# Slot attention with GRU updates and mixture-of-experts feed-forward

A Trainium2 kernel in raw Bass, and a series of changes to it. Each change is traced through the code, then its result is given.

The kernel runs 32 batches as four sets of `PAIR` = 8, each with `ITERS` = 3 rounds of slot attention and GRU gates, then a routed feed-forward over 8 experts. The SP loads data, the PE does matmuls and transposes into PSUM, the ACT does table functions and the high float16 halves, the Pool does roots and scaling, and the DVE does reductions, low halves and mixing. Mostly while one set is in its feed-forward part, the context of the next set is loaded into a ring of `RAW` = 3 `ctx_raw` slots, squared, scaled and split into `ctx_rows`. Counting semaphores order everything: `nth(i, per, n)` is the count after `n` steps of set `i`, and `Chain` makes an engine wait for its own preceding instruction.

## The inputs

The reference program's inputs, by name, type and shape:

~~~text
x: float32 [32, 56, 128]
ctx_1024: float32 [32, 1500, 128]
L0_xattn_Wq: float32 [128, 128]
L0_xattn_Wk: float32 [128, 128]
L0_xattn_Wv: float32 [128, 128]
L0_xattn_gru_wih: float32 [384, 128]
L0_xattn_gru_whh: float32 [384, 128]
L0_xattn_gru_bih: float32 [384]
L0_xattn_gru_bhh: float32 [384]
L0_xattn_slot_norm_w: float32 [128]
L0_xattn_input_norm_w: float32 [128]
L0_ffn_router_w: float32 [8, 128]
L0_ffn_w1: float32 [8, 512, 128]
L0_ffn_w2: float32 [8, 128, 512]
~~~

## The kernel

This version passes the check below. Parts that the changes do not touch are left out, as marked.

~~~python
from contextlib import ExitStack
import numpy as np
import concourse.bass as bass
from concourse import mybir
from concourse.alu_op_type import AluOpType as ALU
ACT = mybir.ActivationFunctionType
F32, F16 = mybir.dt.float32, mybir.dt.float16
AX_X = mybir.AxisListType.X
BATCH, SLOTS, D = 32, 56, 128
TOKENS = 1500
TP = 125
TPE = TP + 1
CHUNKS = TOKENS // TP
HALF = CHUNKS // 2
HI, LO = 0, 1
ITERS = 3
PAIR = 8
NPAIR = BATCH // PAIR
GROUP = 2
NG = PAIR // GROUP
GW = GROUP * SLOTS
PW = PAIR * SLOTS
ROWS = 2 * SLOTS
RT = PW // ROWS
STEPS = ITERS * PAIR
GSTEPS = ITERS * NG
RAW = 3
BANK = 512
TILE_TURNS = 2 * BANK // D
CTILES = 2 * CHUNKS // TILE_TURNS
EXPERTS, HIDDEN = 8, 512
HC = HIDDEN // D
CH = EXPERTS * HC
DOWN_LAG = CTILES
HRING = 4
PADW = PW + D - ROWS
WTILES = EXPERTS
SCALE = float(D) ** -0.5
CTX_UP, QK_UP, ATTN_UP, W_UP = 64.0, 64.0, 2.0 ** 15, 64.0
EPS_RMS, EPS_ATTN, EPS_LN = 1e-6, 1e-6, 1e-5
DMA = 16
XDMA_ROWS = 112
def slot_attention_moe(nc, x, ctx, wq, wk, wv, wih, whh, bih, bhh, slot_w, input_w, router, w1, w2, out):
    with ExitStack() as stack:
        def sb(name, shape, dt=F32):
            return stack.enter_context(nc.sbuf_tensor(name, shape, dt))
        def psum(name, shape):
            return stack.enter_context(nc.psum_tensor(name, shape, F32))
        def sem(name):
            return stack.enter_context(nc.semaphore(name))
# ... lines 51 to 80 left out
        row_rstd = sb("row_rstd", [ROWS, RT])
        ycols = sb("ycols", [128, PW])
        ycols16 = sb("ycols16", [128, 2, PW], F16)
        hidden = sb("hidden", [128, HRING, 2, PADW], F16)
        w1_t = sb("w1_t", [128, 2, EXPERTS, HIDDEN], F16)
        w2_t = sb("w2_t", [128, 2, EXPERTS, HIDDEN], F16)
        router_raw = sb("router_raw", [EXPERTS, D])
        router_t = sb("router_t", [128, EXPERTS])
        early = soft[:, :, :, :].rearrange("p r c k -> p (r c k)")
        stage = early[:, 0:2 * HC * D].rearrange("p (s c d) -> p s c d", s=2, c=HC)
        gru_raw = early[:, 2 * HC * D:2 * HC * D + 6 * D].rearrange("p (g d) -> p g d", d=D)
        wih_t = early[:, 2 * HC * D + 6 * D:2 * HC * D + 9 * D]
        wq_sb = sb("wq_sb", [128, D])
        wk_sb = sb("wk_sb", [128, D])
        wv_sb = sb("wv_sb", [128, D])
        wx_t = sb("wx_t", [128, 3 * D])
        wh_t = sb("wh_t", [128, 3 * D])
        wqk = sb("wqk", [128, D])
        vec_raw = sb("vec_raw", [8, D])
# ... lines 100 to 121 left out
        rs_m = sb("rs_m", [ROWS, RT])
        mix = sb("mix", [ROWS, RT, EXPERTS])
        score_ps = psum("score_ps", [128, 4, 512])
        upd_ps = psum("upd_ps", [128, 2, 512])
        gru_ps = psum("gru_ps", [128, 2, 512])
        Q_COLS, QT_COLS, SSQ_COL = slice(0, D), slice(D, D + GW), slice(D + GW, D + GW + 1)
        consts_ready = sem("consts_ready")
        wq_loaded, wk_loaded, wv_loaded = sem("wq_loaded"), sem("wk_loaded"), sem("wv_loaded")
        vec_loaded, gruw_loaded, router_loaded = sem("vec_loaded"), sem("gruw_loaded"), sem("router_loaded")
        stage_loaded = [sem("stage_loaded0"), sem("stage_loaded1")]
        ctx_loaded = [sem(f"ctx_loaded{r}") for r in range(RAW)]
        x_loaded, out_stored = sem("x_loaded"), sem("out_stored")
        setup_mm, setup_copied = sem("setup_mm"), sem("setup_copied")
        wtile_turned, wtile_copied = sem("wtile_turned"), sem("wtile_copied")
        squared, ssq_ready, ctx_scaled = sem("squared"), sem("ssq_ready"), sem("ctx_scaled")
        rows_hi_ready, rows_ready, ctx_turned = sem("rows_hi_ready"), sem("rows_ready"), sem("ctx_turned")
        cols_turned = [sem(f"cols_turned{b}") for b in range(PAIR)]
        cols_by_dve, cols_by_act = sem("cols_by_dve"), sem("cols_by_act")
        scores_ready, max_ready, shift_ready = sem("scores_ready"), sem("max_ready"), sem("shift_ready")
# ... lines 141 to 163 left out
        LN_PER = 3
        LNT_PER = 2 * RT
        assert NG == RT and GW == ROWS
        def ln_tile(t):
            return RT + t + 1
        def tile_done_at(n):
            t, rest = divmod(n - LAG - GROUP - 1, GROUP)
            t -= GSTEPS - NG
            return t if 0 <= t < RT and rest == 0 else None
        def nth(i, per, n):
            return i * per + n
        def wait(eng, semaphore, value):
            eng.wait_ge(semaphore, value)
        def wait_reuse(eng, semaphore, i, per, n):
            if n >= 1:
                eng.wait_ge(semaphore, nth(i, per, n))
        class Chain:
            def __init__(self, eng, semaphore):
                self.eng, self.semaphore, self.base, self.count = eng, semaphore, 0, 0
            def enter(self, base):
                self.base, self.count = base, 0
            def link(self, ins):
                self.count += 1
                ins.then_inc(self.semaphore, 1)
                self.eng.wait_ge(self.semaphore, self.base + self.count)
        PRODUCTS = ((HI, HI), (HI, LO), (LO, HI))
        LAST = GSTEPS - 1
        FIRST_TILES = (RT - 1) * ROWS
        def gate_bank(gs):
            return score_ps[:, 0] if gs == LAST else gru_ps[:, 0]
        LAG = 3
        PREP = PAIR + 2
        EARLY = 2
        QUERIES_AT, TURN_Q_AT = 5 * HC + 1, 6 * HC + 3
        def early_at(n):
            b, rest = divmod(n - STEPS, GROUP)
            return b if 0 <= b < EARLY and rest == 0 else None
        ROUNDS = STEPS + LAG + 1
        def gates_at(n):
            gs, rest = divmod(n - LAG - 1, GROUP)
            return gs if 0 <= gs < GSTEPS and rest == 0 else None
        def slots_at(n):
            return gates_at(n - 1)
        def queries_at(n):
            m, rest = divmod(n + 2, GROUP)
            return m if rest == 0 and NG <= m < GSTEPS else None
        def up_home(n):
            return (score_ps if n % 4 < 2 else upd_ps)[:, n % 2, 0:PW]
        def cand_home(gs):
            return upd_ps[:, gs % 2, 2 * GW:3 * GW]
        def z_cand_home(gs):
            return upd_ps[:, gs % 2, 3 * GW:4 * GW]
        def squares(b):
            return ctx_cols[0:TP, b].rearrange("p h c d -> p (h c d)").bitcast(F32)\
                .rearrange("p (c d) -> p c d", c=CHUNKS)
        def cols_tile(b, t):
            flat = ctx_cols[:, b].rearrange("p h c d -> p (h c d)").bitcast(F32)
            return flat[:, t * BANK:(t + 1) * BANK]
        def raw_uses(b):
            return len(range(b % RAW, PAIR, RAW))
        def batch_of(i, b):
            return i * PAIR + b
        block = stack.enter_context(nc.Block())
        @block.sync
        def _(sp):
            def load_ctx(j, b):
                r = b % RAW
                src = ctx[batch_of(j, b):batch_of(j, b) + 1].rearrange("o (p c) d -> p (o c) d", c=CHUNKS)
                if b >= RAW:
                    wait(sp, rows_ready, nth(j, PAIR, b - RAW + 1))
                elif j > 0:
                    wait(sp, rows_ready, nth(j, PAIR, b + RAW * (raw_uses(b) - 1) + 1 - PAIR))
                sp.dma_start(ctx_raw[0:XDMA_ROWS, r], src[0:XDMA_ROWS]).then_inc(ctx_loaded[r], DMA)
                sp.dma_start(ctx_raw[XDMA_ROWS:TP, r], src[XDMA_ROWS:TP]).then_inc(ctx_loaded[r], DMA)
            def turn_ctx(j, b):
                wait(sp, rows_ready, nth(j, PAIR, b + 1))
                sp.dma_start(ctx_cols[:, b].rearrange("p h c d -> p (h c) d"),
                             ctx_rows[:, b].rearrange("p h c d -> p (h c d)"), transpose=True)\
                    .then_inc(cols_turned[b], DMA)
            def rows_of(t, j):
                return t[j * PAIR:(j + 1) * PAIR].rearrange("(t b) k d -> (b k) t d", b=2)
            load_ctx(0, 0)
            sp.dma_start(x_in[:], rows_of(x, 0)).then_inc(x_loaded, DMA)
            sp.dma_start(wq_sb[:], wq).then_inc(wq_loaded, DMA)
            sp.dma_start(wk_sb[:], wk).then_inc(wk_loaded, DMA)
            sp.dma_start(vec_raw[0:3, :], bih.rearrange("(g d) -> g d", d=D)).then_inc(vec_loaded, DMA)
            sp.dma_start(vec_raw[3:6, :], bhh.rearrange("(g d) -> g d", d=D)).then_inc(vec_loaded, DMA)
            sp.dma_start(vec_raw[6:7, :], slot_w.rearrange("(g d) -> g d", d=D)).then_inc(vec_loaded, DMA)
            sp.dma_start(vec_raw[7:8, :], input_w.rearrange("(g d) -> g d", d=D)).then_inc(vec_loaded, DMA)
            sp.dma_start(wv_sb[:], wv).then_inc(wv_loaded, DMA)
            sp.dma_start(gru_raw[:, 0:3, :], wih.rearrange("(g p) d -> p g d", p=128)).then_inc(gruw_loaded, DMA)
            sp.dma_start(gru_raw[:, 3:6, :], whh.rearrange("(g p) d -> p g d", p=128)).then_inc(gruw_loaded, DMA)
            sp.dma_start(router_raw[:], router).then_inc(router_loaded, DMA)
            load_ctx(0, 1)
            load_ctx(0, 2)
            zeros = hidden[0:128 - TP, :, :, :].rearrange("p r h w -> p (r h w)")[:, 0:2 * CHUNKS * D]
            sp.wait_ge(zeros_ready, 1)
            sp.dma_start(ctx_rows[TP:128].rearrange("p b h c d -> p b (h c d)"),
                         zeros.unsqueeze(1).to_broadcast([128 - TP, PAIR, 2 * CHUNKS * D])).then_inc(pads_filled, DMA)
            def load_weights(t):
                if t >= 2:
                    sp.wait_ge(wtile_turned, t - 1)
                if t < WTILES:
                    src = w1[t].rearrange("(c p) d -> p c d", p=128)
                else:
                    src = w2[t - WTILES].rearrange("d (c p) -> d c p", p=128)
                sp.dma_start(stage[:, t % 2], src).then_inc(stage_loaded[t % 2], DMA)
            load_weights(0)
            load_weights(1)
            for k in range(1, PAIR):
                if k + RAW - 1 < PAIR:
                    load_ctx(0, k + RAW - 1)
                load_weights(2 * k)
                load_weights(2 * k + 1)
            def body(i, more):
                if more:
                    for b in range(RAW):
                        load_ctx(i + 1, b)
                    wait(sp, x1_ready, nth(i, RT, RT))
                    sp.dma_start(x_in[:], rows_of(x, i + 1)).then_inc(x_loaded, DMA)
                    for b in range(PAIR):
                        if b + RAW < PAIR:
                            load_ctx(i + 1, b + RAW)
                        turn_ctx(i + 1, b)
                wait(sp, mixed, nth(i, EXPERTS, EXPERTS))
                sp.dma_start(rows_of(out, i), acc[:]).then_inc(out_stored, DMA)
            sp.wait_ge(pads_filled, DMA)
            for i in range(NPAIR):
                body(i, i < NPAIR - 1)
            sp.wait_ge(out_stored, DMA * (NPAIR + 1))
        @block.tensor
        def _(pe):
            def turn_ctx(j, b, t):
                n = CTILES * b + t
                if t == 0:
                    wait(pe, rows_ready, nth(j, PAIR, b + 1))
                if t == 2:
                    wait_reuse(pe, cols_by_dve, j, PAIR, b + 1)
                else:
                    wait_reuse(pe, cols_by_act, j, 2 * PAIR, 2 * (b - 1) + t + 1)
                bank = upd_ps[:, n % 2, :].bitcast(F16)
                for k in range(TILE_TURNS):
                    part, c = divmod(TILE_TURNS * t + k, CHUNKS)
                    mm = pe.transpose(bank[:, k * D:(k + 1) * D], ctx_rows[:, b, part, c, :], ident16[:, :])
                mm.then_inc(ctx_turned, 1)
            def turn_normed(n):
                wait(pe, normed_ready, n)
                for t in range(RT):
                    mm = pe.transpose(gru_ps[:, 1, t * ROWS:(t + 1) * ROWS], normed[:, t, :],
                                      ident[0:ROWS, 0:ROWS])
                mm.then_inc(normed_turned, RT)
            def turn_slots(i, t):
                wait(pe, h_ready, nth(i, GSTEPS, GSTEPS - NG + t + 1))
                wait_reuse(pe, x1_ready, i, RT, t)
                pe.transpose(gru_ps[0:ROWS, 1, t * D:(t + 1) * D], h[:, t, :], ident[:, :]).then_inc(h_turned, 1)
            def turn_ffn_input(i, t):
                if t == 0:
                    wait(pe, shift_ready, nth(i, STEPS, STEPS))
                wait(pe, normed_ready, nth(i, LNT_PER, ln_tile(t)))
                home = score_ps[:, 2, 0:ROWS] if t == RT - 1 else score_ps[:, 3, t * ROWS:(t + 1) * ROWS]
                pe.transpose(home, normed[:, t, :], ident[0:ROWS, 0:ROWS]).then_inc(normed_turned, 1)
            def queries(i, m):
                g = m % NG
# ... lines 327 to 342 left out
            def turn_q(i, m):
                wait(pe, q_ready, nth(i, GSTEPS, m + 1))
                pe.transpose(gru_ps[:, 1, QT_COLS], q_rows[:, :], ident[0:GW, 0:GW]).then_inc(q_turned, 1)
# ... lines 346 to 392 left out
            GATE_COLS = [slice(k * GW, (k + 1) * GW) for k in range(4)]
# ... lines 394 to 413 left out
            def up(i, n):
                e, c = divmod(n, HC)
                wait_reuse(pe, hid_ready, i, CH, n - 3)
                for k, (wp, yp) in enumerate(PRODUCTS):
                    mm = pe.matmul(up_home(n), w1_t[:, wp, e, c * D:(c + 1) * D], ycols16[:, yp, :],
                                   start=(k == 0), stop=(k == 2))
                mm.then_inc(up_ready, 1)
            def down(i, n):
                e, c = divmod(n, HC)
# ... lines 423 to 425 left out
                for t in range(RT):
                    for k, (hp, wp) in enumerate(PRODUCTS):
                        mm = pe.matmul(score_ps[:, 2 + e % 2, t * D:(t + 1) * D],
                                       hidden[:, n % HRING, hp, t * ROWS:t * ROWS + D],
                                       w2_t[:, wp, e, c * D:(c + 1) * D], start=(c == 0 and t == 0 and k == 0),
                                       stop=(c == HC - 1 and k == 2), skip_group_check=True)
                mm.then_inc(down_ready, 1)
            pe.wait_ge(consts_ready, 1)
            pe.wait_ge(vec_loaded, 4 * DMA)
            pe.transpose(gru_ps[:, 0, 0:8], vec_raw[:, :], ident[0:8, 0:8]).then_inc(setup_mm, 1)
            pe.wait_ge(wq_loaded, DMA)
            pe.wait_ge(wk_loaded, DMA)
            pe.matmul(score_ps[:, 0, 0:D], wq_sb[:, :], wk_sb[:, :], start=True, stop=True).then_inc(setup_mm, 1)
            turn_normed(RT)
            pe.wait_ge(gruw_loaded, 2 * DMA)
            for side in range(2):
                for g in range(3):
                    mm = pe.transpose(score_ps[:, 1 + side, g * D:(g + 1) * D], gru_raw[:, 3 * side + g, :], ident[:, :])
                mm.then_inc(setup_mm, 1)
            pe.wait_ge(router_loaded, DMA)
            pe.transpose(score_ps[:, 3, 0:EXPERTS], router_raw[:, :], ident[0:EXPERTS, 0:EXPERTS]).then_inc(setup_mm, 1)
            pe.wait_ge(wv_loaded, DMA)
            pe.wait_ge(setup_copied, 5)
            pe.matmul(score_ps[:, 0, 0:3 * D], wv_sb[:, :], wih_t[:, :], start=True, stop=True).then_inc(setup_mm, 1)
            pe.wait_ge(setup_copied, 6)
            pe.wait_ge(pads_filled, DMA)
            for k in range(1, PREP):
                if 0 <= k - 2 < PAIR:
                    turn_ctx(0, k - 2, 2)
                for t in (2 * k - 2, 2 * k - 1):
                    if t < 2 * WTILES:
                        pe.wait_ge(stage_loaded[t % 2], DMA * (t // 2 + 1))
                        if t >= 4:
                            pe.wait_ge(wtile_copied, t - 3)
                        for c in range(HC):
                            mm = pe.transpose(score_ps[:, t % 4, c * D:(c + 1) * D], stage[:, t % 2, c, :], ident[:, :])
                        mm.then_inc(wtile_turned, 1)
                if k - 1 < PAIR:
                    turn_ctx(0, k - 1, 0)
                    turn_ctx(0, k - 1, 1)
                if k == 3:
                    first_queries(0)
                if k == 6:
                    turn_first_q(0)
            pe.wait_ge(wtile_copied, 2 * WTILES)
            scores(0, 0)
            def body(i, more):
# ... lines 473 to 497 left out
                turn_slots(i, 1)
                update_lo(i, STEPS - 1)
                gates_of_updates(i, LAST - 1)
                gates_of_updates(i, LAST)
                turn_ffn_input(i, 0)
                turn_slots(i, 2)
                turn_slots(i, 3)
                turn_ffn_input(i, 1)
                turn_ffn_input(i, 2)
                for t in range(RT):
                    if t == 0:
                        wait(pe, cols_ready, nth(i, LN_PER, 2))
                    if t == RT - 1:
                        turn_ffn_input(i, RT - 1)
                        wait(pe, cols_ready, nth(i, LN_PER, 3))
                    mm = pe.matmul(gru_ps[0:ROWS, 0, t * EXPERTS:(t + 1) * EXPERTS],
                                   ycols[:, t * ROWS:(t + 1) * ROWS], router_t[:, :], start=True, stop=True)
                mm.then_inc(logits_ready, 1)
                if i == 0:
                    pe.wait_ge(wtile_copied, 2 * WTILES)
                wait(pe, y_split, nth(i, 2, 2))
                for n in range(CH + DOWN_LAG):
                    if n < CH:
                        up(i, n)
                    if n >= DOWN_LAG:
                        down(i, n - DOWN_LAG)
                    if more and n == 4 * HC + 2:
                        turn_normed(nth(i + 1, LNT_PER, RT))
                    if more and n == QUERIES_AT:
                        first_queries(i + 1)
# ... lines 528 to 534 left out
        EXP_TANH = "exp_and_others"
        @block.scalar
        def _(act):
            def square_ctx(j, b):
                wait(act, ctx_loaded[b % RAW], nth(j, 2 * DMA * raw_uses(b), 2 * DMA * (b // RAW + 1)))
                nc.scalar.activation(squares(b), ctx_raw[0:TP, b % RAW], ACT.Square, scale=1.0 / CTX_UP)\
                    .then_inc(squared, 1)
            def rows_hi(j, b):
                wait(act, ctx_scaled, nth(j, PAIR, b + 1))
                nc.scalar.copy(ctx_rows[0:TP, b, HI], ctx_raw[0:TP, b % RAW]).then_inc(rows_hi_ready, 1)
            def copy_turned(j, b, t):
                wait(act, ctx_turned, nth(j, CTILES * PAIR, CTILES * b + t + 1))
                nc.scalar.copy(cols_tile(b, t), upd_ps[:, (CTILES * b + t) % 2, :]).then_inc(cols_by_act, 1)
            def copy_cols(dst, bank, n):
                wait(act, normed_turned, n)
                nc.scalar.copy(dst, bank[:, 0:PW]).then_inc(cols_ready, 1)
            def square_h(i, m):
                wait(act, h_ready, nth(i, GSTEPS, m - NG + 1))
                wait_reuse(act, q_mm, i, GSTEPS, m)
                nc.scalar.activation(h_sq[:, :], h[:, m % NG, :], ACT.Square).then_inc(h_squared, 1)
            def sum_of_squares(i, m):
                wait(act, q_mm, nth(i, GSTEPS, m + 1))
                nc.scalar.activation(h_ms[:, :], gru_ps[0:GW, 1, SSQ_COL], ACT.Identity, bias=h_eps[:, :], scale=1.0)\
                    .then_inc(h_ms_ready, 1)
            def scale_q(i, m):
                wait(act, h_rstd_ready, nth(i, GSTEPS, m + 1))
                nc.scalar.activation(q_rows[:, :], gru_ps[0:GW, 1, Q_COLS], ACT.Copy, scale=h_rstd[:, :])\
                    .then_inc(q_ready, 1)
            def qk_hi(i, m):
                wait(act, q_turned, nth(i, GSTEPS, m + 1))
                nc.scalar.activation(qk[:, m % NG, HI, :], gru_ps[:, 1, QT_COLS], ACT.Copy, scale=key_scale[:, :])\
                    .then_inc(qk_hi_ready, 1)
            def first_square_h(i):
                nc.scalar.activation(ycols[:, :], hflat, ACT.Square).then_inc(h_squared, NG)
# ... lines 569 to 578 left out
            def first_qk_hi(i):
                wait(act, q_turned, nth(i, GSTEPS, NG))
                nc.scalar.activation(qk[:, :, HI, :], gru_ps[:, 0, 0:PW].rearrange("p (g w) -> p g w", g=NG), ACT.Copy,
                                     scale=key_scale[:, :]).then_inc(qk_hi_ready, NG)
# ... lines 583 to 587 left out
            for k in range(1, PREP):
# ... lines 589 to 594 left out
                for t in (2 * k - 2, 2 * k - 1):
                    if t < 2 * WTILES:
                        act.wait_ge(wtile_turned, t + 1)
                        w = w1_t if t < WTILES else w2_t
                        nc.scalar.mul(w[:, HI, t % WTILES, :], score_ps[:, t % 4, :], W_UP).then_inc(wtile_hi, 1)
                if k - 1 < PAIR:
                    copy_turned(0, k - 1, 1)
                if k == 2:
                    wait(act, cols_ready, nth(0, LN_PER, 1))
                    first_square_h(0)
                if k == 3:
                    first_sum_of_squares(0)
                if k == 5:
                    scale_first_q(0)
                if k == 6:
                    first_qk_hi(0)
            def gate_tanh(i, gs):
                wait(act, gates_mm, nth(i, GSTEPS, gs + 1))
                wait_reuse(act, z_ready, i, GSTEPS, gs)
                for part in range(2):
                    nc.scalar.activation(gates[:, part * GW:(part + 1) * GW],
                                         gate_bank(gs)[:, part * GW:(part + 1) * GW], ACT.Tanh,
                                         bias=half_rz[:, part:part + 1], scale=0.5).then_inc(gates_tanh, 1)
            def gate_of_state(i, gs):
                wait(act, gates_tanh, nth(i, 2 * GSTEPS, 2 * gs + 2))
                wait_reuse(act, h_ready, i, GSTEPS, gs - 1)
                nc.scalar.activation(z_gate[:, gs % 2, :], gates[:, GW:2 * GW], ACT.Identity, bias=half_col[:, :],
                                     scale=0.5).then_inc(z_ready, 1)
            def candidate(i, gs):
                wait(act, npre_ready, nth(i, GSTEPS, gs + 1))
                nc.scalar.activation(cand_home(gs), npre[:, :], ACT.Tanh, bias=vec[:, 2:3]).then_inc(cand_ready, 1)
# ... lines 626 to 641 left out
            def body(i, more):
# ... lines 643 to 671 left out
                attn_hi(i, STEPS - 1)
                if more:
                    square_ctx(i + 1, 1)
                gate_tanh(i, LAST - 1)
                gate_of_state(i, LAST - 1)
                candidate(i, LAST - 1)
                gate_tanh(i, LAST)
                gate_of_state(i, LAST)
                candidate(i, LAST)
                for n, (cols, bank) in enumerate(((slice(0, FIRST_TILES), score_ps[:, 3, 0:FIRST_TILES]),
                                                  (slice(FIRST_TILES, PW), score_ps[:, 2, 0:ROWS]))):
                    wait(act, normed_turned, nth(i, LNT_PER, ln_tile(RT - 2 + n)))
                    nc.scalar.copy(ycols[:, cols], bank).then_inc(cols_ready, 1)
                    nc.scalar.copy(ycols16[:, HI, cols], bank).then_inc(y_hi_ready, 1)
                wait(act, router_shift, nth(i, 1, 1))
                nc.scalar.activation(rs_e[:], rs_z[:], ACT.Exp).then_inc(router_exp, 1)
                act.preload_act_table(ACT.Gelu)
                def hid_hi(n):
                    wait(act, gelu_ready, nth(i, CH, n + 1))
                    wait_reuse(act, down_ready, i, CH, n - HRING + 1)
                    nc.scalar.copy(hidden[:, n % HRING, HI, 0:PW], up_home(n)).then_inc(hid_hi_ready, 1)
                for n in range(CH):
                    wait(act, up_ready, nth(i, CH, n + 1))
                    nc.scalar.activation(up_home(n), up_home(n), ACT.Gelu, scale=1.0 / W_UP).then_inc(gelu_ready, 1)
                    if n >= 1:
                        hid_hi(n - 1)
                    e, c = divmod(n, HC)
                    if more:
                        if c == 3 and EARLY <= e + 2 < PAIR:
                            square_ctx(i + 1, e + 2)
                        if n == 2:
                            rows_hi(i + 1, 0)
                        if e >= 1 and c == 0:
                            rows_hi(i + 1, e)
                        if n == 4 * HC + 3:
                            copy_cols(hflat, gru_ps[:, 1], nth(i + 1, LNT_PER, RT))
                        if n == QUERIES_AT - 1:
                            wait(act, cols_ready, nth(i + 1, LN_PER, 1))
                            first_square_h(i + 1)
                        if n == QUERIES_AT + 1:
                            first_sum_of_squares(i + 1)
                        if n == TURN_Q_AT - 1:
                            scale_first_q(i + 1)
# ... lines 715 to 722 left out
        def _(pool):
            chain = Chain(pool, pool_order)
            CTX_LINKS, LN_LINKS = 2, 1
            PRO = 4 + CTX_LINKS * PAIR + LN_LINKS
            PER = CTX_LINKS * PAIR + LN_LINKS + LN_LINKS * RT
            def root_ctx(j, b):
                r = b % 2
                wait(pool, ssq_ready, nth(j, PAIR, b + 1))
                chain.link(nc.gpsimd.tensor_tensor(ctx_ms[0:TP, r], ssq[0:TP, r], ssq_eps[0:TP, :], ALU.add))
                chain.link(nc.gpsimd.tensor_tensor(ctx_rstd[0:TP, r], ctx_ms[0:TP, r], mhalf[0:TP, :], ALU.pow))
            def multiply_ctx(b):
                rows = ctx_raw[0:TP, b % RAW]
                nc.gpsimd.tensor_tensor(rows, rows, ctx_rstd[0:TP, b % 2].unsqueeze(2).to_broadcast([TP, CHUNKS, D]),
                                        ALU.mult).then_inc(ctx_scaled, 1)
            def scale_ctx(j, b):
                root_ctx(j, b)
                multiply_ctx(b)
            def rstd_rows(n):
                wait(pool, var_ready, n)
                chain.link(nc.gpsimd.tensor_tensor(row_var[:, :], mv[:, :, 1], var_eps[:, :], ALU.add))
                nc.gpsimd.tensor_tensor(row_rstd[:, :], row_var[:, :], mhalf[0:ROWS, 0:RT], ALU.pow)\
                    .then_inc(rstd_ready, RT)
            def rstd_tile(i, t):
                wait(pool, var_ready, nth(i, LNT_PER, ln_tile(t)))
                chain.link(nc.gpsimd.tensor_tensor(row_var[:, t:t + 1], mv[:, t, 1:2], var_eps[:, 0:1], ALU.add))
                nc.gpsimd.tensor_tensor(row_rstd[:, t:t + 1], row_var[:, t:t + 1], mhalf[0:ROWS, 0:1], ALU.pow)\
                    .then_inc(rstd_ready, 1)
            def rstd_h(i, m):
                wait(pool, h_ms_ready, nth(i, GSTEPS, m + 1))
                nc.gpsimd.tensor_tensor(h_rstd[:, :], h_ms[:, :], mhalf[0:GW, 0:1], ALU.pow).then_inc(h_rstd_ready, 1)
            def first_rstd_h(i):
                wait(pool, h_ms_ready, nth(i, GSTEPS, NG))
                nc.gpsimd.tensor_tensor(first_rstd[:, :], first_ms[:, :], mhalf[0:GW, 0:NG], ALU.pow)\
                    .then_inc(h_rstd_ready, NG)
# ... lines 757 to 765 left out
            chain.link(nc.gpsimd.memset(mhalf[:, :], -0.5))
            chain.link(nc.gpsimd.tensor_copy(ident16[:, :], ident[:, :]))
            nc.gpsimd.tensor_copy(ones16[:, :], ones[:, :]).then_inc(consts_ready, 1)
            nc.gpsimd.memset(hidden[:, :, :, :].rearrange("p r h w -> p (r h w)"), 0.0).then_inc(zeros_ready, 1)
            rstd_rows(RT)
            for b in range(PAIR):
                scale_ctx(0, b)
                if b == 4:
                    first_rstd_h(0)
            def keep_slots(i, gs):
                wait(pool, z_ready, nth(i, GSTEPS, gs + 1))
                nc.gpsimd.tensor_tensor(zh[:, gs % 2, :], z_gate[:, gs % 2, :], h[:, gs % NG, :], ALU.mult)\
                    .then_inc(zh_ready, 1)
            def attn_lo(i, s):
                wait(pool, attn_hi_ready, nth(i, STEPS, s + 1))
                nc.gpsimd.tensor_tensor(attn[0:TP, s % 3, LO], soft[0:TP, s % 4], attn[0:TP, s % 3, HI],
                                        ALU.subtract).then_inc(attn_ready, 1)
            def body(i, more):
                chain.enter(PRO + i * PER)
                for n in range(STEPS - 1):
                    if queries_at(n) is not None:
                        rstd_h(i, queries_at(n))
                    if slots_at(n) is not None:
                        keep_slots(i, slots_at(n))
                    if n >= 2:
                        attn_lo(i, n - 2)
                    if n >= 1:
                        s = n - 1
                        wait(pool, rden_ready, nth(i, STEPS, s + 1))
                        a = soft[0:TP, s % 4]
                        nc.gpsimd.tensor_tensor(a, a, rden[0:TP, s % 2].unsqueeze(2).to_broadcast([TP, CHUNKS, SLOTS]),
                                                ALU.mult).then_inc(soft_ready, 1)
                keep_slots(i, LAST - 2)
                attn_lo(i, STEPS - 3)
                attn_lo(i, STEPS - 2)
                attn_lo(i, STEPS - 1)
                rstd_tile(i, 0)
                if more:
                    root_ctx(i + 1, 0)
                keep_slots(i, LAST - 1)
                keep_slots(i, LAST)
                for t in range(1, RT):
                    rstd_tile(i, t)
                if more:
                    wait(pool, normed_ready, nth(i, LNT_PER, ln_tile(RT - 1)))
                    multiply_ctx(0)
                if more:
                    for e in range(1, EXPERTS):
                        scale_ctx(i + 1, e)
                        if e == EXPERTS - 2:
                            first_rstd_h(i + 1)
                        if e == 2:
                            rstd_rows(nth(i + 1, LNT_PER, RT))
            for i in range(NPAIR):
                body(i, i < NPAIR - 1)
        @block.vector
        def _(dve):
            chain = Chain(dve, dve_order)
            LN_LINKS, ROUTER_LINKS = 1, 17
            PRO = 2 + LN_LINKS
            PER = LN_LINKS + LN_LINKS * RT + ROUTER_LINKS
            def sum_squares(j, b):
                wait(dve, squared, nth(j, PAIR, b + 1))
                wait_reuse(dve, ctx_scaled, j, PAIR, b - 1)
                nc.vector.tensor_reduce(ssq[0:TP, b % 2], squares(b), AX_X, ALU.add).then_inc(ssq_ready, 1)
            def rows_lo(j, b):
                wait(dve, rows_hi_ready, nth(j, PAIR, b + 1))
                nc.vector.tensor_tensor(ctx_rows[0:TP, b, LO], ctx_raw[0:TP, b % RAW], ctx_rows[0:TP, b, HI],
                                        ALU.subtract).then_inc(rows_ready, 1)
            def copy_turned(j, b):
                wait(dve, ctx_turned, nth(j, CTILES * PAIR, CTILES * b + 1))
                nc.vector.tensor_copy(cols_tile(b, 0), upd_ps[:, (CTILES * b) % 2, :]).then_inc(cols_by_dve, 1)
            def row_stats(src):
                for t in range(RT):
                    ins = nc.vector.bn_stats(stats[:, t, :], src[:, t, :])
                chain.link(ins)
                nc.vector.memset(spare[:, :], 0.0)
                for t in range(RT):
                    ins = nc.vector.bn_aggr(mv[:, t, :], stats[:, t, :])
                ins.then_inc(var_ready, RT)
            def normalize(src, n):
                wait(dve, rstd_ready, n)
                for t in range(RT):
                    ins = nc.vector.tensor_scalar(normed[:, t, :], src[:, t, :], mv[:, t, 0:1], row_rstd[:, t:t + 1],
                                                  ALU.subtract, ALU.mult)
                ins.then_inc(normed_ready, RT)
            def add_slots(i, t):
                wait(dve, h_turned, nth(i, RT, t + 1))
# ... lines 854 to 870 left out
            def first_qk_lo(i):
                wait(dve, qk_hi_ready, nth(i, GSTEPS, NG))
                nc.vector.scalar_tensor_tensor(out=qk[:, :, LO, :],
                                               in0=gru_ps[:, 0, 0:PW].rearrange("p (g w) -> p g w", g=NG),
                                               scalar=key_scale[:, :], in1=qk[:, :, HI, :],
                                               op0=ALU.mult, op1=ALU.subtract).then_inc(qk_ready, NG)
# ... lines 877 to 921 left out
            def wide(a):
                return a.unsqueeze(2).to_broadcast([ROWS, RT, EXPERTS])
            def router_probs(i):
                logits = gru_ps[0:ROWS, 0, 0:RT * EXPERTS].rearrange("p (t e) -> p t e", e=EXPERTS)
                wait(dve, logits_ready, nth(i, 1, 1))
                chain.link(nc.vector.tensor_reduce(rs_m[:], logits, AX_X, ALU.max))
                nc.vector.tensor_tensor(rs_z[:], logits, wide(rs_m[:]), ALU.subtract).then_inc(router_shift, 1)
                wait(dve, router_exp, nth(i, 1, 1))
                chain.link(nc.vector.tensor_reduce(rs_m[:], rs_e[:], AX_X, ALU.add))
                chain.link(nc.vector.reciprocal(rs_m[:], rs_m[:]))
                chain.link(nc.vector.tensor_tensor(rs_p[:], rs_e[:], wide(rs_m[:]), ALU.mult))
            def largest(src, dst):
                chain.link(nc.vector.tensor_reduce(rs_m[:], src[:], AX_X, ALU.max))
                chain.link(nc.vector.tensor_tensor(rs_k[:], src[:], wide(rs_m[:]), ALU.is_equal))
                chain.link(nc.vector.tensor_tensor(rs_k[:], rs_k[:], rank[:], ALU.mult))
                chain.link(nc.vector.tensor_reduce(rs_m[:], rs_k[:], AX_X, ALU.max))
                chain.link(nc.vector.tensor_tensor(dst[:], rs_k[:], wide(rs_m[:]), ALU.is_equal))
            def second_largest():
                chain.link(nc.vector.scalar_tensor_tensor(out=rs_q[:], in0=rs_1[:], scalar=-2.0, in1=rs_p[:],
                                                          op0=ALU.mult, op1=ALU.add))
                largest(rs_q, rs_z)
            def mix_weights():
                chain.link(nc.vector.tensor_tensor(mix[:], rs_1[:], rs_z[:], ALU.add))
                chain.link(nc.vector.scalar_tensor_tensor(out=mix[:], in0=mix[:], scalar=1.0 / W_UP, in1=rs_p[:],
                                                          op0=ALU.mult, op1=ALU.mult))
            def banks(n):
                return score_ps[0:TP, 2 * (n % 2):2 * (n % 2) + 2, 0:HALF * SLOTS].rearrange("p h (c k) -> p h c k", k=SLOTS)
            def den_home(s, k):
                o = HALF * SLOTS + k * CHUNKS
                return score_ps[0:TP, 2 * ((s + 1) % 2) + 1, o:o + CHUNKS]
            def maxima(i, n):
                wait(dve, scores_ready, nth(i, STEPS, n + 1))
                nc.vector.tensor_reduce(top[0:TP, n % 2], banks(n), AX_X, ALU.max).then_inc(max_ready, 1)
# ... lines 955 to 960 left out
            def slot_sums(i, s):
                wait(dve, exp_ready, nth(i, STEPS, s + 1))
                nc.vector.tensor_reduce(den_home(s, 0), soft[0:TP, s % 4], AX_X, ALU.add).then_inc(den_ready, 1)
# ... lines 964 to 1007 left out
            def body(i, more):
# ... lines 1009 to 1055 left out
                add_slots(i, 3)
                for t in range(1, RT):
                    norm_tile(i, t)
                for n, (cols, bank) in enumerate(((slice(0, FIRST_TILES), score_ps[:, 3, 0:FIRST_TILES]),
                                                  (slice(FIRST_TILES, PW), score_ps[:, 2, 0:ROWS]))):
                    wait(dve, y_hi_ready, nth(i, 2, n + 1))
                    wait(dve, cols_ready, nth(i, LN_PER, n + 2))
                    nc.vector.tensor_tensor(ycols16[:, LO, cols], bank, ycols16[:, HI, cols], ALU.subtract)\
                        .then_inc(y_split, 1)
                router_probs(i)
                if more:
                    sum_squares(i + 1, 1)
                for n in range(CH + HC):
                    e, c = divmod(n, HC)
                    if 1 <= n <= CH:
                        k = n - 1
                        wait(dve, hid_hi_ready, nth(i, CH, k + 1))
                        nc.vector.tensor_tensor(hidden[:, k % HRING, LO, 0:PW], up_home(k),
                                                hidden[:, k % HRING, HI, 0:PW], ALU.subtract).then_inc(hid_ready, 1)
                    if n == 1:
                        largest(rs_p, rs_1)
                    if n == 2:
                        second_largest()
                    if n == 3:
                        mix_weights()
                    if e >= 1 and c == 2:
                        wait(dve, down_ready, nth(i, CH, HC * e))
                        if e >= 2:
                            wait(dve, mixed, nth(i, EXPERTS, e - 1))
                        for t in range(RT):
                            ins = nc.vector.scalar_tensor_tensor(
                                out=acc[:, t, :], in0=score_ps[0:ROWS, 2 + (e - 1) % 2, t * D:(t + 1) * D],
                                scalar=mix[:, t, e - 1:e], in1=acc[:, t, :], op0=ALU.mult, op1=ALU.add)
                        ins.then_inc(mixed, 1)
                    if more:
                        if EARLY <= e + 1 < PAIR and c == 0:
                            sum_squares(i + 1, e + 1)
                        if n == 3:
                            rows_lo(i + 1, 0)
                        if 1 <= e < PAIR and c == 1:
                            rows_lo(i + 1, e)
                        if n == HC + 3:
                            wait(dve, x_loaded, nth(i + 1, DMA, DMA))
                            row_stats(x_in)
                        if n == 3 * HC + 3:
                            normalize(x_in, nth(i + 1, LNT_PER, RT))
                        if n == TURN_Q_AT + 4:
                            first_qk_lo(i + 1)
            for i in range(NPAIR):
                body(i, i < NPAIR - 1)
_INS = ['x', 'ctx_1024', 'L0_xattn_Wq', 'L0_xattn_Wk', 'L0_xattn_Wv', 'L0_xattn_gru_wih', 'L0_xattn_gru_whh',
        'L0_xattn_gru_bih', 'L0_xattn_gru_bhh', 'L0_xattn_slot_norm_w', 'L0_xattn_input_norm_w',
        'L0_ffn_router_w', 'L0_ffn_w1', 'L0_ffn_w2']
_OUT = ((32, 56, 128), 'float32')
def kernel(**inputs):
# ... lines 1111 to 1116 left out
    for name in _INS:
        a = _np.ascontiguousarray(inputs[name])
        arrays[f"in_{name}_dram"] = a
        args.append(nc.dram_tensor(f"in_{name}_dram", a.shape, _mybir.dt.from_np(a.dtype), kind="ExternalInput").ap())
    dt = _mybir.dt.from_np(_np.dtype(_OUT[1]))
    args.append(nc.dram_tensor("out_0_dram", _OUT[0], dt, kind="ExternalOutput").ap())
# ... lines 1123 to 1126 left out
~~~

## The check

Each version is built for the chip and then run in the instruction-level simulator with its race detector on. The run must end, and the outputs must be finite and agree with the reference within bounds. A version can fail by a data race (a PSUM bank conflict among them), a semaphore race, a deadlock, NaN or inf, wrong values, a read of memory that it has not written, or a refusal by the build. The simulator fills memory that was never written with NaN and refuses most reads of bytes that still belong to an earlier tile.

## Change 1, to the kernel above

This one passes the check and is taken as given; a later change starts from it.

~~~diff
--- before.py
+++ after.py
@@ -504,11 +504,11 @@
                 turn_slots(i, 3)
                 turn_ffn_input(i, 1)
                 turn_ffn_input(i, 2)
+                turn_ffn_input(i, 3)
                 for t in range(RT):
                     if t == 0:
                         wait(pe, cols_ready, nth(i, LN_PER, 2))
                     if t == RT - 1:
-                        turn_ffn_input(i, RT - 1)
                         wait(pe, cols_ready, nth(i, LN_PER, 3))
                     mm = pe.matmul(gru_ps[0:ROWS, 0, t * EXPERTS:(t + 1) * EXPERTS],
                                    ycols[:, t * ROWS:(t + 1) * ROWS], router_t[:, :], start=True, stop=True)
@@ -699,9 +699,7 @@
                     if more:
                         if c == 3 and EARLY <= e + 2 < PAIR:
                             square_ctx(i + 1, e + 2)
-                        if n == 2:
-                            rows_hi(i + 1, 0)
-                        if e >= 1 and c == 0:
+                        if c == 2:
                             rows_hi(i + 1, e)
                         if n == 4 * HC + 3:
                             copy_cols(hflat, gru_ps[:, 1], nth(i + 1, LNT_PER, RT))
@@ -807,7 +805,6 @@
                 for t in range(1, RT):
                     rstd_tile(i, t)
                 if more:
-                    wait(pool, normed_ready, nth(i, LNT_PER, ln_tile(RT - 1)))
                     multiply_ctx(0)
                 if more:
                     for e in range(1, EXPERTS):
@@ -1062,9 +1059,9 @@
                     wait(dve, cols_ready, nth(i, LN_PER, n + 2))
                     nc.vector.tensor_tensor(ycols16[:, LO, cols], bank, ycols16[:, HI, cols], ALU.subtract)\
                         .then_inc(y_split, 1)
-                router_probs(i)
                 if more:
                     sum_squares(i + 1, 1)
+                router_probs(i)
                 for n in range(CH + HC):
                     e, c = divmod(n, HC)
                     if 1 <= n <= CH:
@@ -1090,9 +1087,7 @@
                     if more:
                         if EARLY <= e + 1 < PAIR and c == 0:
                             sum_squares(i + 1, e + 1)
-                        if n == 3:
-                            rows_lo(i + 1, 0)
-                        if 1 <= e < PAIR and c == 1:
+                        if e < PAIR and c == 3:
                             rows_lo(i + 1, e)
                         if n == HC + 3:
                             wait(dve, x_loaded, nth(i + 1, DMA, DMA))
~~~

## Change 2, to the kernel above

~~~diff
--- before.py
+++ after.py
@@ -87,7 +87,10 @@
         router_raw = sb("router_raw", [EXPERTS, D])
         router_t = sb("router_t", [128, EXPERTS])
         early = soft[:, :, :, :].rearrange("p r c k -> p (r c k)")
-        stage = early[:, 0:2 * HC * D].rearrange("p (s c d) -> p s c d", s=2, c=HC)
+        spare_stage = hidden[:, :, :, :].rearrange("p r h w -> p (r h w)").bitcast(F32)
+        stage = [early[:, s * HC * D:(s + 1) * HC * D].rearrange("p (c d) -> p c d", c=HC) for s in range(2)]
+        stage += [spare_stage[:, s * HC * D:(s + 1) * HC * D].rearrange("p (c d) -> p c d", c=HC) for s in range(2)]
+        STAGES = len(stage)
         gru_raw = early[:, 2 * HC * D:2 * HC * D + 6 * D].rearrange("p (g d) -> p g d", d=D)
         wih_t = early[:, 2 * HC * D + 6 * D:2 * HC * D + 9 * D]
         wq_sb = sb("wq_sb", [128, D])
@@ -128,7 +131,7 @@
         consts_ready = sem("consts_ready")
         wq_loaded, wk_loaded, wv_loaded = sem("wq_loaded"), sem("wk_loaded"), sem("wv_loaded")
         vec_loaded, gruw_loaded, router_loaded = sem("vec_loaded"), sem("gruw_loaded"), sem("router_loaded")
-        stage_loaded = [sem("stage_loaded0"), sem("stage_loaded1")]
+        stage_loaded = [sem(f"stage_loaded{s}") for s in range(4)]
         ctx_loaded = [sem(f"ctx_loaded{r}") for r in range(RAW)]
         x_loaded, out_stored = sem("x_loaded"), sem("out_stored")
         setup_mm, setup_copied = sem("setup_mm"), sem("setup_copied")
@@ -261,20 +264,24 @@
             sp.dma_start(ctx_rows[TP:128].rearrange("p b h c d -> p b (h c d)"),
                          zeros.unsqueeze(1).to_broadcast([128 - TP, PAIR, 2 * CHUNKS * D])).then_inc(pads_filled, DMA)
             def load_weights(t):
-                if t >= 2:
-                    sp.wait_ge(wtile_turned, t - 1)
+                if t >= STAGES:
+                    sp.wait_ge(wtile_turned, t - STAGES + 1)
                 if t < WTILES:
                     src = w1[t].rearrange("(c p) d -> p c d", p=128)
                 else:
                     src = w2[t - WTILES].rearrange("d (c p) -> d c p", p=128)
-                sp.dma_start(stage[:, t % 2], src).then_inc(stage_loaded[t % 2], DMA)
+                sp.dma_start(stage[t % STAGES], src).then_inc(stage_loaded[t % STAGES], DMA)
             load_weights(0)
             load_weights(1)
+            sp.wait_ge(pads_filled, DMA)
+            load_weights(2)
+            load_weights(3)
             for k in range(1, PAIR):
                 if k + RAW - 1 < PAIR:
                     load_ctx(0, k + RAW - 1)
-                load_weights(2 * k)
-                load_weights(2 * k + 1)
+                if 2 * k + 3 < 2 * WTILES:
+                    load_weights(2 * k + 2)
+                    load_weights(2 * k + 3)
             def body(i, more):
                 if more:
                     for b in range(RAW):
@@ -287,7 +294,6 @@
                         turn_ctx(i + 1, b)
                 wait(sp, mixed, nth(i, EXPERTS, EXPERTS))
                 sp.dma_start(rows_of(out, i), acc[:]).then_inc(out_stored, DMA)
-            sp.wait_ge(pads_filled, DMA)
             for i in range(NPAIR):
                 body(i, i < NPAIR - 1)
             sp.wait_ge(out_stored, DMA * (NPAIR + 1))
@@ -454,11 +460,11 @@
                     turn_ctx(0, k - 2, 2)
                 for t in (2 * k - 2, 2 * k - 1):
                     if t < 2 * WTILES:
-                        pe.wait_ge(stage_loaded[t % 2], DMA * (t // 2 + 1))
+                        pe.wait_ge(stage_loaded[t % STAGES], DMA * (t // STAGES + 1))
                         if t >= 4:
                             pe.wait_ge(wtile_copied, t - 3)
                         for c in range(HC):
-                            mm = pe.transpose(score_ps[:, t % 4, c * D:(c + 1) * D], stage[:, t % 2, c, :], ident[:, :])
+                            mm = pe.transpose(score_ps[:, t % 4, c * D:(c + 1) * D], stage[t % STAGES][:, c, :], ident[:, :])
                         mm.then_inc(wtile_turned, 1)
                 if k - 1 < PAIR:
                     turn_ctx(0, k - 1, 0)
~~~

The change gives weight staging four slots, two of them laid over `hidden`, and moves the SP's `pads_filled` wait ahead of the loads into those two. Two things are to be checked: whether what staging leaves in columns `PW:PADW` of `hidden` stays out of every result that is read, and whether each use of `hidden` ends before the next one overwrites it.

`hidden` holds eight rows of `PADW` = 464 float16 columns per partition, and `PW` is 448. Staging slots 2 and 3 cover flat columns 0 to 2047, so they lie over the pads of the first four rows, at 448, 912, 1376 and 1840. The Pool's memset precedes the loads, and `hid_hi` and the DVE's subtraction write `0:PW` alone, so weight tiles 14 and 15 stay in the pads.

`down` at `t == 3` reads columns 336 to 463, pads included. Every second float16 there is the low half of a float32 weight. One bit pattern in 32 has all five exponent bits set, and one row's pads hold 8 x 128 = 1024 such halves, so the first `down` takes NaN as an operand. These columns feed output partitions 112 to 127, while the DVE mixes `score_ps[0:ROWS, ...]`; a chip's result would not be harmed, but the simulator's check is broken.

The uses of `hidden` are ordered: `pads_filled` before slots 2 and 3 load, `wtile_turned` at t - 3 before a reload, and the ACT's wait for `wtile_turned` at 16 before its first `hid_hi`.

Verdict: it produces NaN or inf.

Result: the version produced NaN or inf.

~~~text
NonfiniteError: hidden has 31 nan elements, 0.189208984375%
~~~

## Change 3, to the kernel above

~~~diff
--- before.py
+++ after.py
@@ -128,7 +128,7 @@
         consts_ready = sem("consts_ready")
         wq_loaded, wk_loaded, wv_loaded = sem("wq_loaded"), sem("wk_loaded"), sem("wv_loaded")
         vec_loaded, gruw_loaded, router_loaded = sem("vec_loaded"), sem("gruw_loaded"), sem("router_loaded")
-        stage_loaded = [sem("stage_loaded0"), sem("stage_loaded1")]
+        stage_loaded = [sem(f"stage_loaded{s}") for s in range(4)]
         ctx_loaded = [sem(f"ctx_loaded{r}") for r in range(RAW)]
         x_loaded, out_stored = sem("x_loaded"), sem("out_stored")
         setup_mm, setup_copied = sem("setup_mm"), sem("setup_copied")
@@ -287,7 +287,6 @@
                         turn_ctx(i + 1, b)
                 wait(sp, mixed, nth(i, EXPERTS, EXPERTS))
                 sp.dma_start(rows_of(out, i), acc[:]).then_inc(out_stored, DMA)
-            sp.wait_ge(pads_filled, DMA)
             for i in range(NPAIR):
                 body(i, i < NPAIR - 1)
             sp.wait_ge(out_stored, DMA * (NPAIR + 1))
~~~

The change allocates four `stage_loaded` semaphores in place of two and removes the SP's `pads_filled` wait ahead of its `body` loop. Two things are to be checked: whether the SP's `turn_ctx` transposes are ordered behind the DMA that fills `ctx_rows[TP:128]`, and whether the `stage_loaded` entries that `load_weights` increments are those that the PE waits on.

The SP's `turn_ctx(1, 0)` reads all 128 partitions of `ctx_rows`, the three filled by DMA included. The Trainium skill's page on DMA states that one queue does not order a later DMA behind an earlier one's writes, so a semaphore has to. `turn_ctx(1, 0)` waits for `rows_ready` at 9, the step of `rows_lo(1, 0)`. That waits for `rows_hi_ready` at 9, from `rows_hi(1, 0)` in the ACT's expert turn 2. The ACT gets there after `up_ready` at 1, and the PE issues its first `up` behind its own `pe.wait_ge(pads_filled, DMA)`. A count of 9 therefore implies that the full 16 of `pads_filled` has arrived. Later transposes wait for higher counts of `rows_ready`.

`load_weights(t)` steps `stage_loaded[t % 2]` by 16, and the PE waits on `stage_loaded[t % 2]` for `DMA * (t // 2 + 1)`. Both use entries 0 and 1. Sixteen tiles give each entry eight steps, 128, and tiles 14 and 15 wait for 128. Entries 2 and 3 are allocated but take part in no load or wait here. A slot's reload still waits for `wtile_turned` at t - 1.

Verdict: it passes the check.

Result: the version passed the check.

## Change 4, on top of change 1

~~~diff
--- before.py
+++ after.py
@@ -610,7 +610,6 @@
                     first_qk_hi(0)
             def gate_tanh(i, gs):
                 wait(act, gates_mm, nth(i, GSTEPS, gs + 1))
-                wait_reuse(act, z_ready, i, GSTEPS, gs)
                 for part in range(2):
                     nc.scalar.activation(gates[:, part * GW:(part + 1) * GW],
                                          gate_bank(gs)[:, part * GW:(part + 1) * GW], ACT.Tanh,
~~~

The change removes from `gate_tanh` the `wait_reuse` on `z_ready` that preceded its two writes of `gates`. Two things are to be checked: whether `gate_of_state` has finished reading `gates[:, GW:2 * GW]` before the next `gate_tanh` overwrites it, and whether the reader of `gates[:, 0:GW]` is finished by then through the waits that remain.

At the tail of the ACT's `body` stand `gate_of_state(i, LAST - 1)`, `candidate(i, LAST - 1)` and `gate_tanh(i, LAST)`, with `LAST` = 11. The first reads `gates[:, GW:2 * GW]` and, in the first set, steps `z_ready` to 11. The third writes the same columns at `part` 1, since `gates` is not indexed by step. The removed line waited for `z_ready` at 11.

Two waits are left between them: `npre_ready` at 11 in `candidate` and `gates_mm` at 12 in `gate_tanh`. One counts candidate inputs, the other matmuls into `gate_bank(11)`, which is `score_ps[:, 0]`. Neither is the step that `gate_of_state` gives when its read is over. The Trainium skill's page on ScalarE states that back-to-back ACTIVATEs overlap, so a place in the queue does not show that the read has ended. The write for step 11 is unordered behind the read of step 10.

`gates[:, 0:GW]` is the other half, in a GRU the reset gate, which enters the candidate's input. `candidate` holds the ACT for that input, `npre_ready` at 11, before the next tanh, so the race lies on the state half.

Verdict: it fails with a data race.

Result: the version failed with a data race.

~~~text
RaceCondition: Single-core race (core 0)
WRITE(gates) without proper synchronization with prior op READ(gates) which is Activation instruction #193, but this WRITE is only synchronized with Activation instructions through #192.
Prior Instruction I-13617 : ACT Activation wait:S[h_ready]>=9 out=[dt.float32@z_gate_set:[[224, 128], [1, 112]]] in=[dt.float32@gates_set+112:[[224, 128], [1, 112]], dt.float32@half_col_set:[[1, 128], [1, 1]], 0.5, 0] func=ActivationFunctionType.Identity  update:S[z_ready]++1
Current Instruction I-13622 : ACT Activation out=[dt.float32@gates_set+112:[[224, 128], [1, 112]]] in=[dt.float32@score_ps_set+112:[[2048, 128], [1, 112]], dt.float32@half_rz_set+1:[[2, 128], [1, 1]], 0.5, 0] func=ActivationFunctionType.Tanh  update:S[gates_tanh]++1
~~~

## Change 5, to the kernel above

~~~diff
--- before.py
+++ after.py
@@ -515,6 +515,7 @@
                 mm.then_inc(logits_ready, 1)
                 if i == 0:
                     pe.wait_ge(wtile_copied, 2 * WTILES)
+                    pe.wait_ge(zeros_ready, 2)
                 wait(pe, y_split, nth(i, 2, 2))
                 for n in range(CH + DOWN_LAG):
                     if n < CH:
@@ -678,6 +679,8 @@
                 gate_tanh(i, LAST)
                 gate_of_state(i, LAST)
                 candidate(i, LAST)
+                if more:
+                    square_ctx(i + 1, 2)
                 for n, (cols, bank) in enumerate(((slice(0, FIRST_TILES), score_ps[:, 3, 0:FIRST_TILES]),
                                                   (slice(FIRST_TILES, PW), score_ps[:, 2, 0:ROWS]))):
                     wait(act, normed_turned, nth(i, LNT_PER, ln_tile(RT - 2 + n)))
@@ -772,6 +775,8 @@
                 scale_ctx(0, b)
                 if b == 4:
                     first_rstd_h(0)
+            pool.wait_ge(wtile_turned, 2 * WTILES)
+            nc.gpsimd.memset(hidden[:, :, :, PW:PADW], 0.0).then_inc(zeros_ready, 1)
             def keep_slots(i, gs):
                 wait(pool, z_ready, nth(i, GSTEPS, gs + 1))
                 nc.gpsimd.tensor_tensor(zh[:, gs % 2, :], z_gate[:, gs % 2, :], h[:, gs % NG, :], ALU.mult)\
@@ -1063,8 +1068,9 @@
                     nc.vector.tensor_tensor(ycols16[:, LO, cols], bank, ycols16[:, HI, cols], ALU.subtract)\
                         .then_inc(y_split, 1)
                 router_probs(i)
-                if more:
-                    sum_squares(i + 1, 1)
+                largest(rs_p, rs_1)
+                second_largest()
+                mix_weights()
                 for n in range(CH + HC):
                     e, c = divmod(n, HC)
                     if 1 <= n <= CH:
@@ -1072,13 +1078,7 @@
                         wait(dve, hid_hi_ready, nth(i, CH, k + 1))
                         nc.vector.tensor_tensor(hidden[:, k % HRING, LO, 0:PW], up_home(k),
                                                 hidden[:, k % HRING, HI, 0:PW], ALU.subtract).then_inc(hid_ready, 1)
-                    if n == 1:
-                        largest(rs_p, rs_1)
-                    if n == 2:
-                        second_largest()
-                    if n == 3:
-                        mix_weights()
-                    if e >= 1 and c == 2:
+                    if e >= 1 and c == 3:
                         wait(dve, down_ready, nth(i, CH, HC * e))
                         if e >= 2:
                             wait(dve, mixed, nth(i, EXPERTS, e - 1))
@@ -1088,16 +1088,22 @@
                                 scalar=mix[:, t, e - 1:e], in1=acc[:, t, :], op0=ALU.mult, op1=ALU.add)
                         ins.then_inc(mixed, 1)
                     if more:
-                        if EARLY <= e + 1 < PAIR and c == 0:
-                            sum_squares(i + 1, e + 1)
+                        if n == 1:
+                            sum_squares(i + 1, 1)
+                        if n == 2:
+                            rows_lo(i + 1, 0)
                         if n == 3:
-                            rows_lo(i + 1, 0)
-                        if 1 <= e < PAIR and c == 1:
+                            sum_squares(i + 1, 2)
+                        if n == HC + 1:
+                            rows_lo(i + 1, 1)
+                        if 2 <= e < PAIR and c == 0:
                             rows_lo(i + 1, e)
-                        if n == HC + 3:
+                        if 1 <= e < PAIR - 2 and c == 2:
+                            sum_squares(i + 1, e + 2)
+                        if n == HC + 1:
                             wait(dve, x_loaded, nth(i + 1, DMA, DMA))
                             row_stats(x_in)
-                        if n == 3 * HC + 3:
+                        if n == 3 * HC + 1:
                             normalize(x_in, nth(i + 1, LNT_PER, RT))
                         if n == TURN_Q_AT + 4:
                             first_qk_lo(i + 1)
~~~

The change adds a second `zeros_ready` step that clears the pad columns of `hidden`, calls `square_ctx(i + 1, 2)` before the feed-forward part, and reorders the DVE's work. Two things are to be checked: whether the DVE's later `mixed` step leaves no cycle with the PE's waits, and whether every `squared` count that `sum_squares` awaits matches the batch it reads.

The DVE now mixes expert `e - 1` at `c == 3`, turn 4e + 3, after `down_ready` at 4e. That step belongs to `down` 4e - 1, issued in PE turn 4e + 2. There `up` waits for `hid_ready` at 4e - 1, and `down` reads the `hidden` entry that the DVE finishes in its turn 4e. Both come before turn 4e + 3, so no cycle arises, and turn 35 still mixes expert 7.

In the second context set `squared` starts at 8. `square_ctx(1, 0)` and `square_ctx(1, 1)` make 10, the new call for batch 2 makes 11, and the expert loop at `e == 0`, `c == 3` squares batch 2 again as 12. `sum_squares(1, 2)`, now in DVE turn 3, waits for 11 and for `ctx_scaled` at 9. The second squaring follows `hid_hi(2)` in ACT turn 3, whose step also admits the DVE to turn 3. It rewrites `squares(2)` in `ctx_cols` with nothing ordering it against the DVE's reduction.

`sum_squares(1, 3)` waits for 12 and would take that squaring for batch 3, but it stands at turn 6, so batch 2 races first.

Verdict: it fails with a data race.

Result: the version failed with a data race.

~~~text
RaceCondition: Single-core race (core 0)
READ(ctx_cols) without proper synchronization with prior op WRITE(ctx_cols) which is Activation instruction #213, but this READ is only synchronized with Activation instructions through #212.
Prior Instruction I-13668 : ACT Activation wait:S[ctx_loaded2]>=96 out=[dt.float32@ctx_cols_set+3072:[[12288, 125], [1, 1536]]] in=[dt.float32@ctx_raw_set+3072:[[4608, 125], [1, 1536]], 0, 0.015625, 0] func=ActivationFunctionType.Square  update:S[squared]++1
Current Instruction I-16926 : DVE TensorReduce wait:S[ctx_scaled]>=9 out=[dt.float32@ssq_set:[[24, 125], [1, 12]]] in=[dt.float32@ctx_cols_set+3072:[[12288, 125], [128, 12], [1, 128]]] op=AluOpType.add axis=AxisListType.X  update:S[ssq_ready]++1
~~~
